# A change to a kernel

A Trainium2 kernel in raw Bass. Each change is traced through the code before it is run; then its result is given, and at the end why.

## The inputs

From the reference program:

~~~python
kernel_name = 'mk_hybrid_d1_jaxref_r8_807b40'
~~~

The reference program's inputs, by name, type and shape:

~~~text
L0_attn_a_x: float32 [2, 2048, 128]
L0_attn_a_w_qkv: float32 [128, 3072]
L0_attn_a_w_conv: float32 [16, 1, 13, 1]
L0_attn_a_w_fc: float32 [1024, 128]
L0_attn_a_b_fc: float32 [128]
L0_attn_b_W_attn: float32 [128, 384]
L0_attn_b_b_attn: float32 [384]
L0_attn_b_W_proj: float32 [128, 128]
L0_attn_b_b_proj: float32 [128]
L0_ffn_w_gate: float32 [352, 128]
L0_ffn_w_up: float32 [352, 128]
L0_ffn_w_down: float32 [128, 352]
~~~

## The kernel

This version passes the check below. Parts that the changes do not touch are left out, as marked.

~~~python
from contextlib import ExitStack
import concourse.bass as bass
from concourse import mybir
F32 = mybir.dt.float32
BF16 = mybir.dt.bfloat16
ALU = mybir.AluOpType
ACT = mybir.ActivationFunctionType
AX = mybir.AxisListType.X
P = 128
B, N = 2, 2048
NT = N // P
TILES = B * NT
H, DH, M = 16, 64, 32
SEG = N // M
HM = H * M
KW = 13
HALO = KW // 2
WO = 114
WI = WO + 2 * HALO
NW = 3
GRP = NW * WO
NG = -(-N // GRP)
NPAD = NG * GRP + 2 * HALO
HG = 4
U = HG * B
CH = H * DH // P
ITERS = 6
F = 352
FK = (P, P, F - 2 * P)
BLK = 16
PN = TILES // 2
QN = TILES // 4
FILL = 4
HB, D = 16, 8
QD = 4
QW = QD * P
RG = 4
HR = HB // RG
VW = D + HR * D
RND = 4194304.0
RND_MIN = RND * (1.0 + 2.0 ** -7)
GATE_BANK, X_BANK, T_BANK, OUT_BANK = 0, 7, 5, 5
FRONT_A, FRONT_B, SCORE_BANK, STATE_BANK, NUM_BANK = 7, 0, 1, 5, 6
TIE = 1.0 - 2.0 ** -23
SQ = (RND / 6.0) ** 0.5
def build(nc, x_d, wqkv_d, wqkvT_d, band_d, wfc_d, bfc_d, wattn_d, battn_d, wproj_d, bproj_d,
          wg_d, wu_d, wd_d, eye_d, scaled_eye_d, tri_d, blockmask_d, headones_d, rowhead_d, valid_d, centre_d, out_d):
    with ExitStack() as ctx:
        def sb(name, shape, dt=F32):
            return ctx.enter_context(nc.sbuf_tensor(name, shape, dt))
        class Signals(dict):
            def __missing__(self, name):
                self[name] = ctx.enter_context(nc.semaphore(name))
                return self[name]
        s = Signals()
        def need(eng, name, value):
            if not (isinstance(value, int) and value <= 0):
                eng.wait_ge(s[name], value)
        X = sb("X", [P, TILES, P])
        eye = sb("eye", [P, P])
# ... lines 61 to 67 left out
        def part(n):
            used[0] += n
            return arena[:, used[0] - n:used[0]]
        AT = arena[:, :].rearrange("p (g n) -> p g n", g=HG)
        XN = part(TILES * P).rearrange("p (t c) -> p t c", c=P)
# ... lines 73 to 77 left out
        XNT = xnt[:, :].rearrange("p (b n) -> p b n", b=B)
        xT = [xnt[:, k * QD * P:(k + 1) * QD * P].rearrange("p (k c) -> p k c", k=QD) for k in range(2)]
# ... lines 80 to 116 left out
        xquant = A1[:, 2 * QD * P:3 * QD * P].rearrange("p (k c) -> p k c", k=QD)
# ... lines 118 to 120 left out
        NWT = 6 * P + F
# ... lines 122 to 143 left out
        xbT, eq, ek, qk = (part(QW) for _ in range(4))
# ... lines 145 to 153 left out
        ps = ctx.enter_context(nc.psum_tensor("ps", [P, 8, 512], F32))
        psf = ps[:, :, :].rearrange("p a b -> p (a b)")
        def banks(k, n, width):
            return psf[:, k * 512:(k + n) * 512].rearrange("p (u n) -> p u n", n=width)
        def ffn_tiles(p, n):
            return p * TILES + n
        def ffn_pairs(p, n):
            return p * PN + n
        def ffn_quads(p, n):
            return p * QN + n
        def up_banks(r):
            return ps[:, 1 + 2 * (r % 2):3 + 2 * (r % 2), 0:F]
        def lin_states(n):
            return n - n // NT if n > 0 else 0
        block = ctx.enter_context(nc.Block())
        @block.sync
        def _(sp):
            xv = x_d.rearrange("b (t p) c -> p (b t) c", p=P)
            for q in range(TILES // QD):
                sp.dma_start(X[:, q * QD:(q + 1) * QD, :], xv[:, q * QD:(q + 1) * QD, :]).then_inc(s[f"x_loaded{q}"], 16)
            sp.wait_ge(s["wn_zeroed"], 1)
            for j, w in enumerate((wg_d, wu_d)):
                sp.dma_start(wn[:, 3 * j * P:(3 * j + 2) * P].rearrange("p (c n) -> p c n", n=P),
                             w[0:2 * P, :].rearrange("(c p) n -> p c n", p=P)).then_inc(s["ffn_loaded"], 16)
                sp.dma_start(wn[0:FK[2], (3 * j + 2) * P:(3 * j + 3) * P], w[2 * P:F, :]).then_inc(s["ffn_loaded"], 16)
            sp.dma_start(wn[:, 6 * P:NWT], wd_d).then_inc(s["ffn_loaded"], 16)
            for t, d in ((eye, eye_d), (kI, scaled_eye_d), (valid, valid_d), (tri, tri_d), (blockmask, blockmask_d),
                         (headones, headones_d), (rowhead, rowhead_d),
                         (centre, centre_d)):
                sp.dma_start(t[tuple(slice(None) for _ in t.shape)], d).then_inc(s["consts_loaded"], 16)
            sp.dma_start(wqkv[:, :], wqkv_d[:, 0:2 * H * DH]).then_inc(s["a_loaded"], 16)
            sp.dma_start(wqkvT, wqkvT_d.rearrange("(c p) n -> p c n", p=P)).then_inc(s["a_loaded"], 16)
            sp.dma_start(wfc[:, :, :], wfc_d.rearrange("(c p) n -> p c n", p=P)).then_inc(s["a_loaded"], 16)
            sp.dma_start(bfc[:, :], bfc_d.rearrange("(a n) -> a n", a=1).to_broadcast([P, P])).then_inc(s["a_loaded"], 16)
            sp.dma_start(band[:, :, :], band_d).then_inc(s["a_loaded"], 16)
            sp.dma_start(wattn[:, :], wattn_d).then_inc(s["b_loaded"], 16)
            for k in range(2):
                sp.dma_start(bias_qk[:, k:k + 1], battn_d[k * P:(k + 1) * P].rearrange("(p a) -> p a", a=1)).then_inc(s["b_loaded"], 16)
            sp.dma_start(bias_v[:, :], battn_d[2 * P:3 * P].rearrange("(a n) -> a n", a=1).to_broadcast([P, P])).then_inc(s["b_loaded"], 16)
            sp.dma_start(wproj[:, :], wproj_d).then_inc(s["b_loaded"], 16)
            sp.dma_start(bproj[:, :], bproj_d.rearrange("(a n) -> a n", a=1).to_broadcast([P, P])).then_inc(s["b_loaded"], 16)
            ov = out_d.rearrange("b (t p) c -> p (b t) c", p=P)
            for k in range(QN):
                sp.wait_ge(s["f_x_done"], ffn_pairs(1, 2 * k + 2))
                sp.dma_start(ov[:, QD * k:QD * (k + 1), :], X[:, QD * k:QD * (k + 1), :]).then_inc(s["stored"], 16)
            sp.wait_ge(s["stored"], 16 * QN)
        @block.gpsimd
        def _(g):
            tt = nc.gpsimd.tensor_tensor
            def blocks(t):
                return t.rearrange("p (k j) -> p k j", j=BLK)
            def ffn(p):
                def scales(name, b, n):
                    g.wait_ge(s[name + "_absmax"], n)
                    nc.gpsimd.tensor_scalar(out=b[:, 2, :], in0=b[:, 0, :], scalar1=1.0 / 6.0, scalar2=1e-12, op0=ALU.mult,
                                            op1=ALU.max).then_inc(s[name + "_scale"], 1)
                def quantise_x(q):
                    n = ffn_quads(p, q)
                    g.wait_ge(s["fx_moved"], n + 1)
                    need(g, "fx_quant", n)
                    tt(out=xgrid, in0=xmoved, in1=xoff[:, :], op=ALU.subtract).then_inc(s["fx_grid"], 1)
                    g.wait_ge(s["fx_grid"], n + 1)
                    need(g, "fx_T", n)
                    tt(out=blocks(xquant.rearrange("p k c -> p (k c)")), in0=blocks(xgrid),
                       in1=xblk[:, 2, :].unsqueeze(2).broadcast_to([P, QD * P // BLK, BLK]), op=ALU.mult).then_inc(s["fx_quant"], 1)
                def quantise_h(r):
                    n, k = ffn_pairs(p, r), r % 2
                    g.wait_ge(s["fh_moved"], n + 1)
                    need(g, "fh_quant", n)
                    tt(out=hgrid, in0=hmoved[k], in1=hoff[k][:, :], op=ALU.subtract).then_inc(s["fh_grid"], 1)
                    g.wait_ge(s["fh_grid"], n + 1)
                    need(g, "fh_T", n - 1)
                    tt(out=blocks(hquant[k].rearrange("p k n -> p (k n)")), in0=blocks(hgrid),
                       in1=hblk[k][:, 2, :].unsqueeze(2).broadcast_to([P, 2 * F // BLK, BLK]), op=ALU.mult).then_inc(s["fh_quant"], 1)
                def residual(r):
                    g.wait_ge(s["f_down_copied"], ffn_pairs(p, r + 1))
                    tt(out=X[:, 2 * r:2 * r + 2, :], in0=X[:, 2 * r:2 * r + 2, :], in1=down[r % 2],
                       op=ALU.add).then_inc(s["f_x_done"], 1)
                for r in range(-FILL, PN + 3):
                    q = (r + FILL) // 2
                    if r % 2 == 0 and q < QN:
                        need(g, "fx_quant", ffn_quads(p, q))
                        scales("fx", xblk, ffn_quads(p, q + 1))
                    if 0 <= r < PN:
                        need(g, "fh_quant", ffn_pairs(p, r - 1))
                        scales("fh", hblk[r % 2], ffn_pairs(p, r + 1))
                    if 0 <= r - 1 < PN:
                        quantise_h(r - 1)
                    if r % 2 and q < QN:
                        quantise_x(q)
                    if p == 0 and 0 <= r - 3 < PN:
                        residual(r - 3)
                    if p == 0 and r >= 6 and r % 2 == 0:
                        layernorm_moments(2, (r - 6) // 2)
                if p == 0:
                    layernorm_moments(2, QN - 1)
            g.memset(wn, 0.0).then_inc(s["wn_zeroed"], 1)
            for b in range(B):
                g.memset(XNT[:, b, 0:HALO], 0.0)
                g.memset(XNT[:, b, HALO + N:NPAD], 0.0)
            for k, c in enumerate((1e-5, -0.5, -1.0, RND * 4.0 / 3.0)):
                g.memset(lnc[:, k:k + 1], c)
# ... lines 256 to 261 left out
            def layernorm_moments(p, q):
                g.wait_ge(s["stats_done"], p * TILES + (q + 1) * QD)
                tiles = slice(q * QD, (q + 1) * QD)
                def const(k):
                    return lnc[:, k:k + 1].broadcast_to([P, QD])
                steps = ((0, mv[:, tiles, 1], const(0), ALU.add), (1, ln[:, 0, tiles], const(1), ALU.pow),
                         (2, mv[:, tiles, 0], const(2), ALU.mult), (3, ln[:, 2, tiles], ln[:, 1, tiles], ALU.mult))
                for k, (o, i0, i1, op) in enumerate(steps):
                    if k in (1, 3):
                        g.wait_ge(s["moment_step"], p * TILES + q * QD + k)
                    tt(out=ln[:, o, tiles], in0=i0, in1=i1, op=op).then_inc(s["moment_step"], 1)
# ... lines 273 to 283 left out
            g.wait_ge(s["xn_done"], TILES)
            tt(out=X[:, :, :], in0=X[:, :, :], in1=bfc[:, :].unsqueeze(1).broadcast_to([P, TILES, P]),
               op=ALU.add).then_inc(s["bfc_added"], 1)
            for k, name in enumerate(("mh_done", "w3_done")):
                g.wait_ge(s[name], 2)
                g.memset(vbd[k], 0.0).then_inc(s["vbd_zeroed"], 1)
            for q in range(QN):
                layernorm_moments(1, q)
            ffn(0)
            def lin_norm(q):
                g.wait_ge(s["moment_step"], 2 * TILES + (q + 1) * QD)
                need(g, "lin_xT_done", q)
                for k in range(QD):
                    t = q * QD + k
                    last = nc.gpsimd.tensor_scalar(out=xb[:, k, :], in0=X[:, t, :], scalar1=rstd[:, t:t + 1],
                                                   scalar2=shift[:, t:t + 1], op0=ALU.mult, op1=ALU.add)
                last.then_inc(s["lin_xb_done"], 1)
                g.wait_ge(s["lin_xb_done"], q + 1)
                tt(out=X[:, q * QD:(q + 1) * QD, :], in0=X[:, q * QD:(q + 1) * QD, :],
                   in1=bproj[:, :].unsqueeze(1).broadcast_to([P, QD, P]), op=ALU.add).then_inc(s["lin_bias_added"], 1)
            def lin_cap(q, t, ready, done):
                g.wait_ge(s[ready], q + 1)
                nc.gpsimd.tensor_scalar(out=t, in0=t, scalar1=1.0, scalar2=0.0, op0=ALU.min, op1=ALU.max).then_inc(s[done], 1)
            def lin_qk(q):
                g.wait_ge(s["lin_kcum_done"], q + 1)
                need(g, "lin_den_done", q)
                tt(out=qk, in0=phq[q % 2], in1=kcum[q % 2], op=ALU.mult).then_inc(s["lin_qk_done"], 1)
            def lin_select(n):
                g.wait_ge(s["lin_raw_copied"], n + 1)
                need(g, "lin_num_done", n - 1)
                nc.gpsimd.affine_select(out=masked[n % 2][:, 8:16, :], in_=raw.rearrange("p (h t) -> p h t", t=P),
                                        pattern=[[0, 8], [1, P]], compare_op=ALU.is_ge, fill=0.0, base=0,
                                        channel_multiplier=-1).then_inc(s["lin_masked_pool"], 1)
            g.wait_ge(s["b_loaded"], 16 * 6)
            lin_norm(0)
            lin_cap(0, eq, "lin_eq_done", "lin_eq_capped")
            lin_cap(0, ek, "lin_ek_done", "lin_ek_capped")
            lin_norm(1)
            lin_qk(0)
            lin_select(0)
            for n in range(TILES):
                q, phase = (n + 1) // QD + 1, (n + 1) % QD
                if n + 1 < TILES:
                    lin_select(n + 1)
                if q < TILES // QD:
                    if phase == 1:
                        lin_cap(q, eq, "lin_eq_done", "lin_eq_capped")
                        lin_cap(q, ek, "lin_ek_done", "lin_ek_capped")
                    if phase == 2:
                        lin_qk(q)
                    if phase == 3 and q + 1 < TILES // QD:
                        lin_norm(q + 1)
                if n % QD == 1 and n > QD:
                    layernorm_moments(3, n // QD - 1)
            layernorm_moments(3, QN - 1)
            ffn(1)
        @block.scalar
        def _(a):
            act = nc.scalar.activation
            def held(name, value):
                a.wait_ge(s[name], value)
                a.nop(nofuse=True)
            for k in range(TILES // 4):
                a.wait_ge(s["xnT_done"], 4 * k + 4)
                b, t = divmod(4 * k, NT)
                act(XNT[:, b, HALO + t * P:HALO + (t + 4) * P], ps[:, k % 2, :], ACT.Copy).then_inc(s["xnT_copied"], 1)
            a.wait_ge(s["w_chain"], 4)
            act(offset[:, 0:NWT], kv[:, 0:NWT], ACT.Abs, scale=RND).then_inc(s["w_abs"], 1)
# ... lines 352 to 394 left out
            def stage_g3(hg):
                act(g3s[:, :, :], G3[:, :, bass.ds(hg * P, P)], ACT.Copy).then_inc(s["g3_staged"], 1)
# ... lines 397 to 416 left out
            def att1_stage(b, i):
                act(xw[:, :], xnt[:, bass.ds(i * GRP + b * NPAD, GRP + 2 * HALO)], ACT.Copy).then_inc(s["xw_staged"], 1)
# ... lines 419 to 422 left out
            def att1_copy(n):
                held("conv_done", n + 1)
                act(AT[:, :, bass.ds(n * GRP, GRP)], ps[:, 4:8, 0:GRP], ACT.Copy).then_inc(s["conv_copied"], 1)
# ... lines 426 to 439 left out
            def ffn(p):
                def normalise(q):
                    n = ffn_quads(p, q)
                    a.wait_ge(s["moment_step"], (p + p + 1) * TILES + (q + 1) * QD)
                    need(a, "fx_moved", n)
                    for k in range(QD):
                        t = q * QD + k
                        last = act(ps[:, X_BANK, k * P:(k + 1) * P], X[:, t, :], ACT.Identity, scale=rstd[:, t:t + 1],
                                   bias=shift[:, t:t + 1])
                    last.then_inc(s["fx_norm"], 1)
                def xT_copy(q):
                    n = ffn_quads(p, q)
                    a.wait_ge(s["fx_T"], n + 1)
                    need(a, "f_up", ffn_tiles(p, (q - 1) * QD))
                    act(xT[q % 2], ps[:, T_BANK, :].rearrange("p (k c) -> p k c", k=QD), ACT.Copy).then_inc(s["fx_T_copied"], 1)
                def silu(t):
                    n = ffn_tiles(p, t)
                    a.wait_ge(s["f_gate"], n + 1)
                    need(a, "f_h", n - 1)
                    act(sil[t % 2], ps[:, GATE_BANK, 0:F], ACT.Silu).then_inc(s["f_silu"], 1)
                def hT_copy(r):
                    n = ffn_pairs(p, r)
                    need(a, "f_down", n - 1)
                    for k in range(2):
                        a.wait_ge(s["fh_T"], 2 * n + k + 1)
                        act(hT[r % 2][:, k, :, :], ps[:, T_BANK + k, 0:3 * P].rearrange("p (c n) -> p c n", c=3),
                            ACT.Copy).then_inc(s["fh_T_copied"], 1)
                def down_copy(r):
                    n = ffn_pairs(p, r)
                    a.wait_ge(s["f_down"], n + 1)
                    need(a, "f_x_done", n - 1)
                    act(down[r % 2], ps[:, T_BANK + 1, 0:2 * P].rearrange("p (k c) -> p k c", k=2), ACT.Copy).then_inc(s["f_down_copied"], 1)
                def offset_x(q):
                    n = ffn_quads(p, q)
                    a.wait_ge(s["fx_ratio"], n + 1)
                    need(a, "fx_grid", n)
                    act(xoff[:, :], ps[:, X_BANK, :], ACT.Abs, scale=RND).then_inc(s["fx_abs"], 1)
                def offset_h(r):
                    n = ffn_pairs(p, r)
                    a.wait_ge(s["fh_ratio"], n + 1)
                    need(a, "fh_grid", n - 1)
                    act(hoff[r % 2][:, :].rearrange("p (k n) -> p k n", k=2), up_banks(r), ACT.Abs, scale=RND).then_inc(s["fh_abs"], 1)
                if p == 1:
                    a.wait_ge(s["lin_x_done"], TILES)
                normalise(0)
                for r in range(-FILL, PN + 3):
                    q = (r + FILL) // 2
                    if 0 <= r - 2 < PN:
                        hT_copy(r - 2)
                    if 0 <= r + 1 < PN:
                        silu(2 * r + 2)
                    if 0 <= r - 2 < PN and p == 0:
                        down_copy(r - 2)
                    if r % 2 == 0 and 0 < q <= QN:
# ... lines 494 to 496 left out
                    if 0 <= r < PN:
                        offset_h(r)
                    if r % 2 == 0 and q < QN:
                        offset_x(q)
                    if r % 2 and q + 1 < QN:
                        normalise(q + 1)
            ffn(0)
            def lin_xbT(q):
                a.wait_ge(s["lin_xT_done"], q + 1)
                need(a, "lin_v_done", q)
                act(xbT, ps[:, FRONT_A, :], ACT.Copy).then_inc(s["lin_xbT_copied"], 1)
            def lin_exps(q):
                a.wait_ge(s["lin_q_done"], q + 1)
                need(a, "lin_phq_done", q)
                act(eq, ps[:, FRONT_B, :], ACT.Exp, bias=bias_qk[:, 0:1]).then_inc(s["lin_eq_done"], 1)
                a.wait_ge(s["lin_k_done"], q + 1)
                need(a, "lin_phk_done", q)
                act(ek, ps[:, FRONT_A, :], ACT.Exp, bias=bias_qk[:, 1:2]).then_inc(s["lin_ek_done"], 1)
            def lin_pk(q):
                a.wait_ge(s["lin_pkT_done"], q + 1)
                need(a, "lin_state_added", lin_states((q - 1) * QD))
                act(pk[q % 2], ps[:, FRONT_A, :].rearrange("p (k c) -> p k c", c=P), ACT.Copy).then_inc(s["lin_pk_copied"], 1)
            def lin_spread(q):
                a.wait_ge(s["lin_rden_done"], q + 1)
                need(a, "lin_rdenT_done", q)
                act(rdenB.rearrange("p (k h i) -> p k h i", k=QD, i=D), rden.unsqueeze(3).broadcast_to([P, QD, HB, D]),
                    ACT.Copy).then_inc(s["lin_rden_spread"], 1)
            def lin_raw(n):
                a.wait_ge(s["lin_s23_done"], n + 1)
                need(a, "lin_masked_pool", n)
                act(raw.rearrange("p (a n) -> p a n", a=2), ps[:, SCORE_BANK + 2:SCORE_BANK + 4, :], ACT.Copy).then_inc(s["lin_raw_copied"], 1)
            def lin_yT(n):
                a.wait_ge(s["lin_num_done"], n + 1)
                need(a, "lin_proj_done", n - 1)
                act(ynT[n % 2], ps[:, NUM_BANK, 0:P], ACT.Copy).then_inc(s["lin_yT_copied"], 1)
            a.wait_ge(s["b_loaded"], 16 * 6)
            lin_xbT(0)
            lin_exps(0)
            lin_pk(0)
            lin_spread(0)
            lin_raw(0)
            lin_xbT(1)
            for n in range(TILES):
                q, phase = (n + 1) // QD + 1, (n + 1) % QD
                if n + 1 < TILES:
                    lin_raw(n + 1)
# ... lines 543 to 546 left out
                        lin_exps(q)
                    if phase == 2:
                        lin_pk(q)
                lin_yT(n)
                if q < TILES // QD and phase == 2:
                    lin_spread(q)
            ffn(1)
        @block.vector
        def _(v):
            tt, ts, stt = nc.vector.tensor_tensor, nc.vector.tensor_scalar, nc.vector.scalar_tensor_tensor
            reduce, copy, recip = nc.vector.tensor_reduce, nc.vector.tensor_copy, nc.vector.reciprocal
            def tile_stats(p, t):
                nc.vector.bn_stats(out=stats[:, t, :], in_=X[:, t, :]).then_inc(s["stats_raw"], 1)
                v.wait_ge(s["stats_raw"], p * TILES + t + 1)
                nc.vector.bn_aggr(out=mv[:, t, :], in_=stats[:, t, :]).then_inc(s["stats_done"], 1)
# ... lines 562 to 574 left out
            def by_block(t):
                return t.rearrange("p (k j) -> p k j", j=BLK)
# ... lines 577 to 672 left out
                def heads(t):
                    return t.rearrange("p (h m) -> p h m", m=M)
                def spread(k, w):
                    return r1[:, k, w * H:(w + 1) * H].unsqueeze(2).broadcast_to([WI, H, M])
# ... lines 677 to 695 left out
            for b in range(B):
                att1(b * NG, 0)
                with v.Fori(1, NG) as i:
                    att1(i + b * NG, i)
            def att_out(n):
                v.wait_ge(s["att_out_done"], n + 1)
                tt(out=X[:, n, :], in0=ps[:, OUT_BANK + n % 2, 0:P], in1=X[:, n, :], op=ALU.add).then_inc(s["att_x_done"], 1)
            v.wait_ge(s["bfc_added"], 1)
            for n in range(TILES):
                att_out(n)
                if n > 0:
                    v.wait_ge(s["att_x_done"], n)
                    tile_stats(1, n - 1)
            v.wait_ge(s["att_x_done"], TILES)
            tile_stats(1, TILES - 1)
            def ffn(p):
                def pair(t):
                    return t.rearrange("p (k n) -> p k n", k=2)
                def blocks(t):
                    return t.rearrange("p k (b j) -> p k b j", j=BLK)
                def inverse(name, b, n):
                    v.wait_ge(s[name + "_scale"], n + 1)
                    recip(out=b[:, 1, :], in_=b[:, 2, :]).then_inc(s[name + "_inverse"], 1)
                def x_blocks():
                    return ps[:, X_BANK:X_BANK + 1, :]
# ... lines 721 to 741 left out
                def gated(t):
                    n = ffn_tiles(p, t)
                    v.wait_ge(s["f_silu"], n + 1)
                    v.wait_ge(s["f_up"], n + 1)
                    up = up_banks(t // 2)[:, t % 2, :]
                    tt(out=up, in0=up, in1=sil[t % 2], op=ALU.mult).then_inc(s["f_h"], 1)
# ... lines 748 to 757 left out
                def move_h(r):
                    n = ffn_pairs(p, r)
                    clamp("fh", hoff[r % 2], n)
                    v.wait_ge(s["fh_offset"], n + 1)
                    need(v, "fh_grid", n - 1)
                    tt(out=pair(hmoved[r % 2]), in0=up_banks(r), in1=pair(hoff[r % 2][:, :]), op=ALU.add).then_inc(s["fh_moved"], 1)
                def residual(r):
                    v.wait_ge(s["f_down"], ffn_pairs(p, r + 1))
                    tt(out=X[:, 2 * r:2 * r + 2, :], in0=ps[:, T_BANK + 1, 0:2 * P].rearrange("p (k c) -> p k c", k=2),
                       in1=X[:, 2 * r:2 * r + 2, :], op=ALU.add).then_inc(s["f_x_done"], 1)
                for r in range(-FILL, PN + (4 if p == 0 else 3)):
                    q = (r + FILL) // 2
                    if 0 <= r < PN:
                        gated(2 * r)
                        gated(2 * r + 1)
                        absmax_h(r)
                    if r % 2 == 0 and q < QN:
# ... lines 775 to 784 left out
                    if p == 0 and 0 <= r - 4 < PN:
                        v.wait_ge(s["f_x_done"], ffn_pairs(p, r - 3))
                        tile_stats(2, 2 * r - 8)
                        tile_stats(2, 2 * r - 7)
                    if 0 <= r < PN:
                        move_h(r)
            ffn(0)
            def lin_phi(q):
                v.wait_ge(s["lin_eq_capped"], q + 1)
                need(v, "lin_qk_done", q - 1)
                stt(out=phq[q % 2], in0=ps[:, FRONT_B, :], scalar=bias_qk[:, 2:3], in1=eq, op0=ALU.add,
                    op1=ALU.max).then_inc(s["lin_phq_done"], 1)
                v.wait_ge(s["lin_ek_capped"], q + 1)
                need(v, "lin_s23_done", (q - 1) * QD)
                stt(out=phk[q % 2], in0=ps[:, FRONT_A, :], scalar=bias_qk[:, 3:4], in1=ek, op0=ALU.add,
                    op1=ALU.max).then_inc(s["lin_phk_done"], 1)
            def lin_scan(q):
                v.wait_ge(s["lin_phk_done"], q + 1)
                need(v, "lin_qk_done", q - 1)
                fresh = q % (NT // QD) == 0
                if not fresh:
                    v.wait_ge(s["lin_kcum_done"], q)
                nc.vector.tensor_tensor_scan(out=kcum[q % 2], data0=one[:, 0:1].broadcast_to([P, QW]), data1=phk[q % 2],
                                             initial=0.0 if fresh else kcum[1 - q % 2][:, QW - 1:QW], op0=ALU.mult,
                                             op1=ALU.add).then_inc(s["lin_kcum_done"], 1)
            def lin_v(q):
                v.wait_ge(s["lin_v_done"], q + 1)
                need(v, "lin_num_done", (q - 1) * QD)
                need(v, "lin_state_added", lin_states((q - 1) * QD))
                tt(out=vbd[q % 2].rearrange("p k (h w) -> p k h w", w=VW)[:, :, :, 0:D],
                   in0=ps[:, FRONT_B, :].rearrange("p (k h j) -> p k h j", k=QD, j=D),
                   in1=bias_v[:, :].rearrange("p (h j) -> p h j", j=D).unsqueeze(1).broadcast_to([P, QD, HB, D]),
                   op=ALU.add).then_inc(s["lin_v_copied"], 1)
            def lin_den(q):
                v.wait_ge(s["lin_den_done"], q + 1)
                ts(out=den, in0=ps[:, FRONT_B, 0:QD * HB].rearrange("p (k h) -> p k h", h=HB), scalar1=1e-6, scalar2=None,
                   op0=ALU.add).then_inc(s["lin_den_copied"], 1)
                v.wait_ge(s["lin_den_copied"], q + 1)
                need(v, "lin_rden_spread", q)
                recip(out=rden, in_=den).then_inc(s["lin_rden_done"], 1)
            def lin_qbd(q):
                v.wait_ge(s["lin_rdenT_done"], q + 1)
                need(v, "lin_num_done", (q - 1) * QD)
                tt(out=qn[q % 2], in0=ps[:, FRONT_A, :], in1=phq[q % 2], op=ALU.mult).then_inc(s["lin_qn_done"], 1)
                v.wait_ge(s["lin_qn_done"], q + 1)
                for h in range(HR):
                    last = ts(out=qbd[q % 2][:, h, :], in0=qn[q % 2], scalar1=rowhead[:, h:h + 1], scalar2=None, op0=ALU.mult)
                last.then_inc(s["lin_qbd_done"], 1)
            def lin_mask(n):
                v.wait_ge(s["lin_s01_done"], n + 1)
                need(v, "lin_num_done", n - 1)
                tt(out=masked[n % 2][:, 0:8, :], in0=psf[:, SCORE_BANK * QW:(SCORE_BANK + 2) * QW].rearrange("p (h t) -> p h t", t=P),
                   in1=tri[:, :].unsqueeze(1).broadcast_to([P, 8, P]), op=ALU.mult).then_inc(s["lin_masked_dve"], 1)
            def lin_state(n):
                v.wait_ge(s["lin_state_added"], lin_states(n + 1))
                need(v, "lin_num_done", n)
                tt(out=state[(n + 1) % 2], in0=ps[:, STATE_BANK, 0:P], in1=blockmask[:, :], op=ALU.mult).then_inc(s["lin_state_copied"], 1)
            def lin_out(n):
                v.wait_ge(s["lin_proj_done"], n + 1)
                v.wait_ge(s["lin_bias_added"], n // QD + 1)
                tt(out=X[:, n, :], in0=ps[:, NUM_BANK, 0:P], in1=X[:, n, :], op=ALU.add).then_inc(s["lin_x_done"], 1)
            def lin_stats(n):
                v.wait_ge(s["lin_x_done"], n + 1)
                tile_stats(3, n)
            v.wait_ge(s["b_loaded"], 16 * 6)
            v.wait_ge(s["vbd_zeroed"], 2)
            ts(out=bias_qk[:, 2:4], in0=bias_qk[:, 0:2], scalar1=1.0, scalar2=None, op0=ALU.add).then_inc(s["lin_bias_qk"], 1)
            v.wait_ge(s["lin_bias_qk"], 1)
            lin_phi(0)
            lin_scan(0)
            lin_v(0)
            lin_den(0)
            lin_qbd(0)
            lin_mask(0)
            for n in range(TILES):
                q, phase = (n + 1) // QD + 1, (n + 1) % QD
                if n > 0:
                    lin_out(n - 1)
                if n + 1 < TILES:
# ... lines 864 to 871 left out
                    lin_scan(q)
                    lin_v(q)
                if (n + 1) % NT:
                    lin_state(n)
                if q < TILES // QD and phase == 2:
                    lin_den(q)
            lin_out(TILES - 1)
            lin_stats(TILES - 1)
            ffn(1)
        @block.tensor
        def _(pe):
            mm, tp = nc.tensor.matmul, nc.tensor.transpose
            pe.wait_ge(s["consts_loaded"], 16 * 8)
            for t in range(TILES):
                pe.wait_ge(s["xn_done"], t + 1)
                k = t // 4
                if t % 4 == 0:
                    need(pe, "xnT_copied", k - 1)
                tp(ps[:, k % 2, (t % 4) * P:(t % 4 + 1) * P], XN[:, t, :], eye[:, :]).then_inc(s["xnT_done"], 1)
            pe.wait_ge(s["w_quant"], 1)
            for g in range(2):
# ... lines 893 to 1030 left out
            for b in range(B):
# ... lines 1032 to 1037 left out
                att1_conv((b + 1) * NG - 1)
            def att_out(n):
                b, t = divmod(n, NT)
                need(pe, "att_x_done", n - 1)
                for g in range(HG):
                    last = mm(ps[:, OUT_BANK + n % 2, 0:P], AT[:, g, b * NG * GRP + t * P:b * NG * GRP + (t + 1) * P], W3[:, B * g + b, :],
                              start=(g == 0), stop=(g == HG - 1))
                last.then_inc(s["att_out_done"], 1)
            pe.wait_ge(s["conv_copied"], 2 * NG)
            for n in range(TILES):
                att_out(n)
            def ffn(p):
                def x_transposes(q, r):
                    n = ffn_quads(p, q)
                    pe.wait_ge(s["fx_quant"], n + 1)
                    need(pe, "fh_T_copied", 2 * ffn_pairs(p, min(max(r - 1, 0), PN)))
                    for k in range(QD):
                        last = tp(ps[:, T_BANK, k * P:(k + 1) * P], xquant[:, k, :], eye[:, :])
                    last.then_inc(s["fx_T"], 1)
                def gate_up(t):
                    n, r = ffn_tiles(p, t), t // 2
                    pe.wait_ge(s["fx_T_copied"], ffn_quads(p, t // QD + 1))
                    need(pe, "f_silu", n)
                    x = xT[t // QD % 2][:, t % QD, :]
                    mm(ps[:, GATE_BANK, 0:F], x, wguT[:, 0:F], start=True, stop=True).then_inc(s["f_gate"], 1)
                    need(pe, "fh_moved", ffn_pairs(p, max(r - 1, 0)))
                    mm(up_banks(r)[:, t % 2, :], x, wguT[:, F:2 * F], start=True, stop=True).then_inc(s["f_up"], 1)
                def h_transposes(r):
                    n = ffn_pairs(p, r)
                    pe.wait_ge(s["fh_quant"], n + 1)
                    need(pe, "fx_T_copied", ffn_quads(p, min((r + 5) // 2, QN)))
                    need(pe, "fh_T_copied", 2 * n)
                    for k in range(2):
                        if k == 1:
                            need(pe, "f_x_done" if p else "f_down_copied", n)
                        for c in range(3):
                            last = tp(ps[0:FK[c], T_BANK + k, c * P:(c + 1) * P], hquant[r % 2][:, k, c * P:c * P + FK[c]], eye[:, :])
                        last.then_inc(s["fh_T"], 1)
                def down_mms(r):
                    n = ffn_pairs(p, r)
                    pe.wait_ge(s["fh_T_copied"], 2 * n + 2)
                    for k in range(2):
                        for c in range(3):
                            last = mm(ps[:, T_BANK + 1, k * P:(k + 1) * P], hT[r % 2][0:FK[c], k, c, :], wdT[0:FK[c], c, :],
                                      start=(c == 0), stop=(c == 2))
                    last.then_inc(s["f_down"], 1)
                for r in range(-FILL, PN + 3):
                    q = (r + FILL) // 2
                    if 0 <= r + 1 < PN:
                        gate_up(2 * r + 2)
                    if 0 <= r - 2 < PN:
                        down_mms(r - 2)
                    if r % 2 == 0 and 0 < q <= QN:
                        x_transposes(q - 1, r)
                    if 0 <= r + 1 < PN:
                        gate_up(2 * r + 3)
                    if 0 <= r - 1 < PN:
                        h_transposes(r - 1)
            pe.wait_ge(s["att_x_done"], TILES)
            ffn(0)
            pe.wait_ge(s["f_x_done"], ffn_pairs(0, PN))
            def lin_transposes(q):
                pe.wait_ge(s["lin_xb_done"], q + 1)
                need(pe, "lin_qn_done", q)
                for k in range(QD):
                    last = tp(ps[:, FRONT_A, k * P:(k + 1) * P], xb[:, k, :], eye[:, :])
                last.then_inc(s["lin_xT_done"], 1)
            def lin_qk_mms(q):
                pe.wait_ge(s["lin_xbT_copied"], q + 1)
                need(pe, "lin_den_copied", q)
                mm(ps[:, FRONT_B, :], wattn[:, 0:P], xbT, start=True, stop=True).then_inc(s["lin_q_done"], 1)
                mm(ps[:, FRONT_A, :], wattn[:, P:2 * P], xbT, start=True, stop=True).then_inc(s["lin_k_done"], 1)
            def lin_v_mms(q):
                pe.wait_ge(s["lin_phq_done"], q + 1)
                for k in range(QD):
                    last = mm(ps[:, FRONT_B, k * P:(k + 1) * P], xbT[:, k * P:(k + 1) * P], wattn[:, 2 * P:3 * P], start=True, stop=True)
                last.then_inc(s["lin_v_done"], 1)
                pe.wait_ge(s["lin_phk_done"], q + 1)
                for k in range(QD):
                    last = tp(ps[:, FRONT_A, k * P:(k + 1) * P], phk[q % 2][:, k * P:(k + 1) * P], eye[:, :])
                last.then_inc(s["lin_pkT_done"], 1)
            def lin_den_mms(q):
                pe.wait_ge(s["lin_qk_done"], q + 1)
                pe.wait_ge(s["lin_v_copied"], q + 1)
                for k in range(QD):
                    last = mm(ps[:, FRONT_B, k * HB:(k + 1) * HB], qk[:, k * P:(k + 1) * P], headones[:, :], start=True, stop=True)
                last.then_inc(s["lin_den_done"], 1)
            def lin_rdenT(q):
                pe.wait_ge(s["lin_rden_spread"], q + 1)
                pe.wait_ge(s["lin_pk_copied"], q + 1)
                for k in range(QD):
                    last = tp(ps[:, FRONT_A, k * P:(k + 1) * P], rdenB[:, k * P:(k + 1) * P], eye[:, :])
                last.then_inc(s["lin_rdenT_done"], 1)
            def lin_scores(n):
                q, k = divmod(n, QD)
                pe.wait_ge(s["lin_qbd_done"], q + 1)
                need(pe, "lin_masked_dve", n)
                for r in range(RG):
                    if r == 2:
                        need(pe, "lin_raw_copied", n)
                    last = mm(ps[:, SCORE_BANK + r, :].rearrange("p (h t) -> p h t", t=P), phk[q % 2][32 * r:32 * r + 32, k * P:(k + 1) * P],
                              qbd[q % 2][32 * r:32 * r + 32, :, k * P:(k + 1) * P], start=True, stop=True)
                    if r == 1:
                        last.then_inc(s["lin_s01_done"], 1)
                last.then_inc(s["lin_s23_done"], 1)
# ... lines 1143 to 1162 left out
                mm(ps[:, STATE_BANK, 0:P], pk[q % 2][:, k, :], vbd[q % 2][:, k, :].rearrange("p (h w) -> p h w", w=VW)[:, :, 0:D],
                   start=n % NT == 0, stop=True, skip_group_check=True).then_inc(s["lin_state_added"], 1)
            def lin_proj(n):
                pe.wait_ge(s["lin_yT_copied"], n + 1)
                mm(ps[:, NUM_BANK, 0:P], ynT[n % 2], wproj[:, :], start=True, stop=True).then_inc(s["lin_proj_done"], 1)
            pe.wait_ge(s["b_loaded"], 16 * 6)
            lin_transposes(0)
            lin_qk_mms(0)
            lin_v_mms(0)
            lin_den_mms(0)
            lin_rdenT(0)
            lin_scores(0)
            lin_transposes(1)
            for n in range(TILES):
                q, phase = (n + 1) // QD + 1, (n + 1) % QD
                front = q < TILES // QD
                if n + 1 < TILES:
                    lin_scores(n + 1)
                if front and phase == 0:
                    lin_transposes(q)
# ... lines 1183 to 1188 left out
                lin_attend(n)
                if (n + 1) % NT:
                    lin_state_mm(n)
                if front and phase == 2:
                    lin_den_mms(q)
                lin_proj(n)
            pe.wait_ge(s["lin_x_done"], TILES)
            ffn(1)
_OUT = (B, N, P)
def kernel(**inputs):
    import numpy as np
    import concourse.bacc as bacc
    from concourse.bass_utils import run_bass_kernel_spmd
    w = {k: np.ascontiguousarray(a) for k, a in inputs.items()}
    qkv = w["L0_attn_a_w_qkv"]
    taps = w["L0_attn_a_w_conv"].reshape(H, KW)
    band = np.zeros((WI, H, WO), taps.dtype)
    for t in range(KW):
        for m in range(WO):
            band[m + t, :, m] = taps[:, t]
    eye = np.eye(P, dtype=np.float32)
    token = np.arange(NG * NW)[None, :] * WO - HALO + np.arange(WI)[:, None]
    blockmask = np.kron(np.eye(HB), np.ones((D, D)))
    headones = np.kron(np.eye(HB), np.ones((D, 1)))
    rowhead = np.tile(np.kron(np.eye(HR), np.ones((D, 1))), (RG, 1))
    arrays = {
        "x": w["L0_attn_a_x"], "wqkv": qkv, "wqkvT": np.ascontiguousarray(qkv.T), "band": band,
        "wfc": w["L0_attn_a_w_fc"], "bfc": w["L0_attn_a_b_fc"], "wattn": w["L0_attn_b_W_attn"],
        "battn": w["L0_attn_b_b_attn"], "wproj": w["L0_attn_b_W_proj"], "bproj": w["L0_attn_b_b_proj"],
        "wg": w["L0_ffn_w_gate"], "wu": w["L0_ffn_w_up"], "wd": w["L0_ffn_w_down"], "eye": eye,
        "scaled_eye": np.stack([7 * eye, 15 * eye, 13 * eye], axis=1),
        "tri": np.triu(np.ones((P, P), np.float32)), "blockmask": blockmask.astype(np.float32),
        "headones": headones.astype(np.float32), "rowhead": rowhead.astype(np.float32),
        "centre": np.eye(WI, WO, -HALO, dtype=np.float32),
        "valid": ((token >= 0) & (token < N)).astype(np.float32),
    }
    nc = bacc.Bacc("TRN2", target_bir_lowering=False, num_devices=1)
    args = {f"{k}_d": nc.dram_tensor(f"in_{k}", a.shape, mybir.dt.from_np(a.dtype), kind="ExternalInput").ap()
            for k, a in arrays.items()}
    out = nc.dram_tensor("out", _OUT, F32, kind="ExternalOutput").ap()
    build(nc, out_d=out, **args)
    r = run_bass_kernel_spmd(nc, [{f"in_{k}": a for k, a in arrays.items()}], core_ids=[0])
    return r.results[0]["out"]
~~~

## The check

Each version is built for the chip and then run in the instruction-level simulator with its race detector on. The run must end, and the outputs must be finite and agree with the reference within bounds. A version can fail by a data race, a semaphore race, a deadlock, NaN or inf, wrong values, a read of memory that it has not written, or a refusal by the build. The simulator fills memory that was never written with NaN and refuses most reads of bytes that still belong to an earlier tile.

## Change 1, to the kernel above

~~~diff
--- before.py
+++ after.py
@@ -41,6 +41,8 @@
 RND_MIN = RND * (1.0 + 2.0 ** -7)
 GATE_BANK, X_BANK, T_BANK, OUT_BANK = 0, 7, 5, 5
 FRONT_A, FRONT_B, SCORE_BANK, STATE_BANK, NUM_BANK = 7, 0, 1, 5, 6
+ATT_FILL = {13: -4, 19: -3, 25: -2, 31: -1}
+LIN_FILL = {27: -4, 28: -3, 29: -2, 30: -1}
 TIE = 1.0 - 2.0 ** -23
 SQ = (RND / 6.0) ** 0.5
 def build(nc, x_d, wqkv_d, wqkvT_d, band_d, wfc_d, bfc_d, wattn_d, battn_d, wproj_d, bproj_d,
@@ -161,6 +163,8 @@
             return p * PN + n
         def ffn_quads(p, n):
             return p * QN + n
+        def x_bank(q):
+            return T_BANK if q > 0 else GATE_BANK
         def up_banks(r):
             return ps[:, 1 + 2 * (r % 2):3 + 2 * (r % 2), 0:F]
         def lin_states(n):
@@ -229,7 +233,7 @@
                     g.wait_ge(s["f_down_copied"], ffn_pairs(p, r + 1))
                     tt(out=X[:, 2 * r:2 * r + 2, :], in0=X[:, 2 * r:2 * r + 2, :], in1=down[r % 2],
                        op=ALU.add).then_inc(s["f_x_done"], 1)
-                for r in range(-FILL, PN + 3):
+                def step(r):
                     q = (r + FILL) // 2
                     if r % 2 == 0 and q < QN:
                         need(g, "fx_quant", ffn_quads(p, q))
@@ -245,8 +249,7 @@
                         residual(r - 3)
                     if p == 0 and r >= 6 and r % 2 == 0:
                         layernorm_moments(2, (r - 6) // 2)
-                if p == 0:
-                    layernorm_moments(2, QN - 1)
+                return step
             g.memset(wn, 0.0).then_inc(s["wn_zeroed"], 1)
             for b in range(B):
                 g.memset(XNT[:, b, 0:HALO], 0.0)
@@ -287,9 +290,7 @@
             for k, name in enumerate(("mh_done", "w3_done")):
                 g.wait_ge(s[name], 2)
                 g.memset(vbd[k], 0.0).then_inc(s["vbd_zeroed"], 1)
-            for q in range(QN):
-                layernorm_moments(1, q)
-            ffn(0)
+            step0, step1 = ffn(0), ffn(1)
             def lin_norm(q):
                 g.wait_ge(s["moment_step"], 2 * TILES + (q + 1) * QD)
                 need(g, "lin_xT_done", q)
@@ -315,12 +316,24 @@
                                         pattern=[[0, 8], [1, P]], compare_op=ALU.is_ge, fill=0.0, base=0,
                                         channel_multiplier=-1).then_inc(s["lin_masked_pool"], 1)
             g.wait_ge(s["b_loaded"], 16 * 6)
-            lin_norm(0)
-            lin_cap(0, eq, "lin_eq_done", "lin_eq_capped")
-            lin_cap(0, ek, "lin_ek_done", "lin_ek_capped")
-            lin_norm(1)
-            lin_qk(0)
+            for n in range(TILES):
+                if n % QD == 0 and n > 0:
+                    layernorm_moments(1, n // QD - 1)
+                if n in ATT_FILL:
+                    step0(ATT_FILL[n])
+            layernorm_moments(1, QN - 1)
+            for r in range(PN + 3):
+                step0(r)
+                if r == 12:
+                    lin_norm(0)
+                if r == 15:
+                    lin_cap(0, eq, "lin_eq_done", "lin_eq_capped")
+                    lin_cap(0, ek, "lin_ek_done", "lin_ek_capped")
+                if r == 16:
+                    lin_norm(1)
+                    lin_qk(0)
             lin_select(0)
+            layernorm_moments(2, QN - 1)
             for n in range(TILES):
                 q, phase = (n + 1) // QD + 1, (n + 1) % QD
                 if n + 1 < TILES:
@@ -335,8 +348,11 @@
                         lin_norm(q + 1)
                 if n % QD == 1 and n > QD:
                     layernorm_moments(3, n // QD - 1)
+                if n in LIN_FILL:
+                    step1(LIN_FILL[n])
             layernorm_moments(3, QN - 1)
-            ffn(1)
+            for r in range(PN + 3):
+                step1(r)
         @block.scalar
         def _(a):
             act = nc.scalar.activation
@@ -451,7 +467,7 @@
                     n = ffn_quads(p, q)
                     a.wait_ge(s["fx_T"], n + 1)
                     need(a, "f_up", ffn_tiles(p, (q - 1) * QD))
-                    act(xT[q % 2], ps[:, T_BANK, :].rearrange("p (k c) -> p k c", k=QD), ACT.Copy).then_inc(s["fx_T_copied"], 1)
+                    act(xT[q % 2], ps[:, x_bank(q), :].rearrange("p (k c) -> p k c", k=QD), ACT.Copy).then_inc(s["fx_T_copied"], 1)
                 def silu(t):
                     n = ffn_tiles(p, t)
                     a.wait_ge(s["f_gate"], n + 1)
@@ -479,11 +495,10 @@
                     a.wait_ge(s["fh_ratio"], n + 1)
                     need(a, "fh_grid", n - 1)
                     act(hoff[r % 2][:, :].rearrange("p (k n) -> p k n", k=2), up_banks(r), ACT.Abs, scale=RND).then_inc(s["fh_abs"], 1)
-                if p == 1:
-                    a.wait_ge(s["lin_x_done"], TILES)
-                normalise(0)
-                for r in range(-FILL, PN + 3):
+                def step(r):
                     q = (r + FILL) // 2
+                    if r == -FILL:
+                        normalise(0)
                     if 0 <= r - 2 < PN:
                         hT_copy(r - 2)
                     if 0 <= r + 1 < PN:
@@ -500,7 +515,8 @@
                         offset_x(q)
                     if r % 2 and q + 1 < QN:
                         normalise(q + 1)
-            ffn(0)
+                return step
+            step0, step1 = ffn(0), ffn(1)
             def lin_xbT(q):
                 a.wait_ge(s["lin_xT_done"], q + 1)
                 need(a, "lin_v_done", q)
@@ -530,10 +546,18 @@
                 need(a, "lin_proj_done", n - 1)
                 act(ynT[n % 2], ps[:, NUM_BANK, 0:P], ACT.Copy).then_inc(s["lin_yT_copied"], 1)
             a.wait_ge(s["b_loaded"], 16 * 6)
-            lin_xbT(0)
-            lin_exps(0)
-            lin_pk(0)
-            lin_spread(0)
+            for r in ATT_FILL.values():
+                step0(r)
+            for r in range(PN + 3):
+                step0(r)
+                if r == 14:
+                    lin_xbT(0)
+                if r == 15:
+                    lin_exps(0)
+                if r == 16:
+                    lin_pk(0)
+                if r == 17:
+                    lin_spread(0)
             lin_raw(0)
             lin_xbT(1)
             for n in range(TILES):
@@ -550,7 +574,12 @@
                 lin_yT(n)
                 if q < TILES // QD and phase == 2:
                     lin_spread(q)
-            ffn(1)
+                if n in LIN_FILL:
+                    if LIN_FILL[n] == -FILL:
+                        a.wait_ge(s["lin_qn_done"], QN)
+                    step1(LIN_FILL[n])
+            for r in range(PN + 3):
+                step1(r)
         @block.vector
         def _(v):
             tt, ts, stt = nc.vector.tensor_tensor, nc.vector.tensor_scalar, nc.vector.scalar_tensor_tensor
@@ -700,14 +729,6 @@
             def att_out(n):
                 v.wait_ge(s["att_out_done"], n + 1)
                 tt(out=X[:, n, :], in0=ps[:, OUT_BANK + n % 2, 0:P], in1=X[:, n, :], op=ALU.add).then_inc(s["att_x_done"], 1)
-            v.wait_ge(s["bfc_added"], 1)
-            for n in range(TILES):
-                att_out(n)
-                if n > 0:
-                    v.wait_ge(s["att_x_done"], n)
-                    tile_stats(1, n - 1)
-            v.wait_ge(s["att_x_done"], TILES)
-            tile_stats(1, TILES - 1)
             def ffn(p):
                 def pair(t):
                     return t.rearrange("p (k n) -> p k n", k=2)
@@ -765,7 +786,7 @@
                     v.wait_ge(s["f_down"], ffn_pairs(p, r + 1))
                     tt(out=X[:, 2 * r:2 * r + 2, :], in0=ps[:, T_BANK + 1, 0:2 * P].rearrange("p (k c) -> p k c", k=2),
                        in1=X[:, 2 * r:2 * r + 2, :], op=ALU.add).then_inc(s["f_x_done"], 1)
-                for r in range(-FILL, PN + (4 if p == 0 else 3)):
+                def step(r):
                     q = (r + FILL) // 2
                     if 0 <= r < PN:
                         gated(2 * r)
@@ -788,7 +809,8 @@
                         tile_stats(2, 2 * r - 7)
                     if 0 <= r < PN:
                         move_h(r)
-            ffn(0)
+                return step
+            step0, step1 = ffn(0), ffn(1)
             def lin_phi(q):
                 v.wait_ge(s["lin_eq_capped"], q + 1)
                 need(v, "lin_qk_done", q - 1)
@@ -850,11 +872,27 @@
             v.wait_ge(s["vbd_zeroed"], 2)
             ts(out=bias_qk[:, 2:4], in0=bias_qk[:, 0:2], scalar1=1.0, scalar2=None, op0=ALU.add).then_inc(s["lin_bias_qk"], 1)
             v.wait_ge(s["lin_bias_qk"], 1)
-            lin_phi(0)
-            lin_scan(0)
-            lin_v(0)
-            lin_den(0)
-            lin_qbd(0)
+            v.wait_ge(s["bfc_added"], 1)
+            for n in range(TILES):
+                att_out(n)
+                if n > 0:
+                    v.wait_ge(s["att_x_done"], n)
+                    tile_stats(1, n - 1)
+                if n in ATT_FILL:
+                    step0(ATT_FILL[n])
+            v.wait_ge(s["att_x_done"], TILES)
+            tile_stats(1, TILES - 1)
+            for r in range(PN + 4):
+                step0(r)
+                if r == 15:
+                    lin_phi(0)
+                if r == 16:
+                    lin_scan(0)
+                    lin_v(0)
+                if r == 17:
+                    lin_den(0)
+                if r == 18:
+                    lin_qbd(0)
             lin_mask(0)
             for n in range(TILES):
                 q, phase = (n + 1) // QD + 1, (n + 1) % QD
@@ -875,9 +913,12 @@
                     lin_state(n)
                 if q < TILES // QD and phase == 2:
                     lin_den(q)
+                if n in LIN_FILL:
+                    step1(LIN_FILL[n])
             lin_out(TILES - 1)
             lin_stats(TILES - 1)
-            ffn(1)
+            for r in range(PN + 3):
+                step1(r)
         @block.tensor
         def _(pe):
             mm, tp = nc.tensor.matmul, nc.tensor.transpose
@@ -1043,16 +1084,13 @@
                     last = mm(ps[:, OUT_BANK + n % 2, 0:P], AT[:, g, b * NG * GRP + t * P:b * NG * GRP + (t + 1) * P], W3[:, B * g + b, :],
                               start=(g == 0), stop=(g == HG - 1))
                 last.then_inc(s["att_out_done"], 1)
-            pe.wait_ge(s["conv_copied"], 2 * NG)
-            for n in range(TILES):
-                att_out(n)
             def ffn(p):
                 def x_transposes(q, r):
                     n = ffn_quads(p, q)
                     pe.wait_ge(s["fx_quant"], n + 1)
                     need(pe, "fh_T_copied", 2 * ffn_pairs(p, min(max(r - 1, 0), PN)))
                     for k in range(QD):
-                        last = tp(ps[:, T_BANK, k * P:(k + 1) * P], xquant[:, k, :], eye[:, :])
+                        last = tp(ps[:, x_bank(q), k * P:(k + 1) * P], xquant[:, k, :], eye[:, :])
                     last.then_inc(s["fx_T"], 1)
                 def gate_up(t):
                     n, r = ffn_tiles(p, t), t // 2
@@ -1081,7 +1119,7 @@
                             last = mm(ps[:, T_BANK + 1, k * P:(k + 1) * P], hT[r % 2][0:FK[c], k, c, :], wdT[0:FK[c], c, :],
                                       start=(c == 0), stop=(c == 2))
                     last.then_inc(s["f_down"], 1)
-                for r in range(-FILL, PN + 3):
+                def step(r):
                     q = (r + FILL) // 2
                     if 0 <= r + 1 < PN:
                         gate_up(2 * r + 2)
@@ -1093,9 +1131,8 @@
                         gate_up(2 * r + 3)
                     if 0 <= r - 1 < PN:
                         h_transposes(r - 1)
-            pe.wait_ge(s["att_x_done"], TILES)
-            ffn(0)
-            pe.wait_ge(s["f_x_done"], ffn_pairs(0, PN))
+                return step
+            step0, step1 = ffn(0), ffn(1)
             def lin_transposes(q):
                 pe.wait_ge(s["lin_xb_done"], q + 1)
                 need(pe, "lin_qn_done", q)
@@ -1166,13 +1203,31 @@
                 pe.wait_ge(s["lin_yT_copied"], n + 1)
                 mm(ps[:, NUM_BANK, 0:P], ynT[n % 2], wproj[:, :], start=True, stop=True).then_inc(s["lin_proj_done"], 1)
             pe.wait_ge(s["b_loaded"], 16 * 6)
-            lin_transposes(0)
-            lin_qk_mms(0)
-            lin_v_mms(0)
-            lin_den_mms(0)
-            lin_rdenT(0)
+            pe.wait_ge(s["conv_copied"], 2 * NG)
+            for n in range(TILES):
+                att_out(n)
+                if n in ATT_FILL:
+                    step0(ATT_FILL[n])
+            for r in range(PN + 3):
+                if r < 2:
+                    pe.wait_ge(s["att_x_done"], TILES - 1 + r)
+                step0(r)
+                if r == 13:
+                    pe.wait_ge(s["fx_moved"], ffn_quads(0, QN))
+                    lin_transposes(0)
+                if r == 14:
+                    pe.wait_ge(s["f_silu"], ffn_tiles(0, TILES))
+                    lin_qk_mms(0)
+                if r == 15:
+                    lin_v_mms(0)
+                if r == 16:
+                    lin_den_mms(0)
+                if r == 17:
+                    lin_rdenT(0)
+            pe.wait_ge(s["fh_moved"], ffn_pairs(0, PN))
             lin_scores(0)
             lin_transposes(1)
+            pe.wait_ge(s["f_down_copied"], PN)
             for n in range(TILES):
                 q, phase = (n + 1) // QD + 1, (n + 1) % QD
                 front = q < TILES // QD
@@ -1192,8 +1247,12 @@
                 if front and phase == 2:
                     lin_den_mms(q)
                 lin_proj(n)
-            pe.wait_ge(s["lin_x_done"], TILES)
-            ffn(1)
+                if n in LIN_FILL:
+                    step1(LIN_FILL[n])
+            for r in range(PN + 3):
+                if r == 1:
+                    pe.wait_ge(s["lin_x_done"], TILES)
+                step1(r)
 _OUT = (B, N, P)
 def kernel(**inputs):
     import numpy as np
~~~

### Trace

1. Hunks in order.
- Constants: `ATT_FILL`, `LIN_FILL`; new `x_bank(q)` (q = 0 gives bank 0, otherwise bank 5).
- Pool: `ffn` returns `step`. `layernorm_moments(1, ...)`, steps -4..-1 and the lin prologue are interleaved. `layernorm_moments(2, 7)` now follows `lin_select(0)`. `step1` is entered at n = 27..30.
- Scalar: `xT_copy` reads `x_bank(q)`; `normalise(0)` moves into step -4; the `lin_x_done` wait goes; a `lin_qn_done` wait enters at n = 27; prologue pieces run at r = 14..17.
- Vector: the `att_out` loop moves and takes steps; prologue pieces run at r = 15..18; `step1` is entered at n = 27..30.
- Tensor: `x_transposes` targets `x_bank(q)`; the `att_x_done`, `f_x_done` and `lin_x_done` gates are replaced by narrower ones; steps run inside both tile loops.

2. Constants: TILES = 32, QD = 4, PN = 16, QN = 8. `range(PN + 3)` is r = 0..18 and vector's `range(PN + 4)` is 0..19. Together with -4..-1 each engine keeps its former step count. The Pool moments inside steps run at r = 6, 8, .., 18 for q = 0..6, and q = 7 comes after the loop.

3. Does the attention interleaving deadlock? Scalar's `normalise(0)` needs `moment_step` 36, from Pool's q = 0 call at n = 4, which needs vector tiles 0..3. Vector reaches step -4 only at n = 13. Pool at n = 16 needs `stats_done` 48, covering tiles up to 15, later than vector's n = 13 step. PE reaches `x_transposes(0, -2)` at n = 25, behind Pool's step -3 at n = 19. Nothing printed closes a cycle. Interiors such as `ratio_x` and `move_x` are left out.

4. Do attention banks meet? `att_out` alternates banks 5 and 6. Normalised x uses bank 7 and the first transposes use bank 0. At n = 31 `gate_up(0)` overwrites bank 0 after `pe.wait_ge(s["fx_T_copied"], ffn_quads(p, t // QD + 1))`, value 1. Its up output and that of `gate_up(1)` go to banks 1 and 2. At r = 0, bank 5 is written after `att_x_done` 31, which covers tile 30. At r = 1, bank 6 can be used after 32. The two waits close both.

5. Does the prologue at the tail of `ffn(0)` deadlock? Pool r = 12 `lin_norm(0)` needs `moment_step` 68, produced at r = 6. PE r = 13 transposes; scalar r = 14 copies; PE r = 14 makes q and k; scalar r = 15 exponentiates; Pool r = 15 caps; vector r = 15 forms phi; PE r = 15 makes v and pkT; vector r = 16 scans; Pool r = 16 does `lin_qk(0)`; PE r = 16 makes den; vector r = 17, scalar r = 17 and PE r = 17 finish rdenT; vector r = 18 makes qbd. The FFN steps beside them need only equal or earlier steps: `down_mms(14)` at PE r = 16 needs `fh_T_copied` 30, from scalar r = 16. Vector r = 19 needs `f_x_done` 16, from Pool r = 18. Then `lin_select(0)` can complete before `layernorm_moments(2, 7)`. No cycle.

6. Banks in that tail. Bank 7 goes to transposes after `fx_moved` 8. Bank 0 goes to q after `f_silu` 32. Banks 1..4 go to scores after `fh_moved` 16, and banks 5 and 6 to the tile loop after `f_down_copied` 16. Each takeover has a wait.

7. Arena aliasing: `AT` covers the arena, and PE reads it until n = 31, while x-side FFN buffers are written from n = 13. Most allocations are left out, so whether these overlap cannot be settled. The first lin arena buffer seen, `xbT`, is written at scalar r = 14, after attention.

8. Second FFN, bank 7: scalar at n = 27 waits `lin_qn_done` 8, after the last vector read of FRONT_A. Bank 0: the quad 7 denominator was read before the rden, spread, rdenT, qn chain, and x quantisation follows that wait. Both ordered. Bank 5 at r = 0 needs `fx_quant` 10, whose last vector producer sits behind the last state copy, `lin_state(30)`. If that move happens only at step -2 (n = 29), the ordering would rest on omitted lines. Bank 6 is guarded by `lin_x_done` 32 at r = 1.

9. Second FFN, banks 1 and 2. PE iteration n = 30 issues, in order, `lin_scores(31)`, `lin_attend(30)`, `lin_state_mm(30)`, `lin_proj(30)` and `step1(-1)`. `lin_scores(31)` writes 512 columns in each of banks 1..4. `step1(-1)` runs `gate_up(0)` and `gate_up(1)`. With r = 0, `up_banks(0)` is banks 1 and 2, columns 0..351. Who still reads there? Vector's `lin_mask(31)`: `in0=psf[:, SCORE_BANK * QW:(SCORE_BANK + 2) * QW]`, exactly banks 1 and 2. Its completion is `lin_masked_dve` 32.

10. Does a wait on PE cover that 32? `gate_up(0)` waits `fx_T_copied` 9 (from the first x quad), `need(f_silu, 32)` and `need(fh_moved, 16)`; the last two were met in `ffn(0)`. `gate_up(1)` needs `f_silu` 33: scalar's silu of tile 0, which depends on the gate bank and not the mask. `lin_scores(31)` waits only `lin_masked_dve` 31. `lin_proj(30)` waits `lin_yT_copied` 31; scalar runs `lin_raw(31)` before `lin_yT(30)`, so banks 3 and 4 gain an order. That chain says nothing of vector's mask. Even a wait on `lin_out(29)` would precede mask 31, since vector begins n = 30 with `lin_out(n - 1)`.

11. Could the hidden `lin_attend(30)` supply it? Its operand is masked tile 30, whose count is 31. The waits in it are not shown, but its data gives no need for tile 31. The former `pe.wait_ge(s["lin_x_done"], TILES)` did cover mask 31; it now stands at r = 1, after banks 1 and 2 are overwritten. The Trainium skill's PSUM page says engines must be semaphore-guarded per bank and quadrant, and that a TensorE write against a VectorE read raises a collision.

12. Forecast: the early `gate_up(0)`/`gate_up(1)` at n = 30 is unordered against the read by `lin_mask(31)` in banks 1 and 2, so a data race is expected. The remaining doubt is hidden waits in `lin_attend` or `lin_state_mm`. The arena overlap of step 7 would be another race, met earlier if it exists.

Verdict before the run: it fails with a data race (chance of passing: 29 in 100).

### Result

The version failed with a data race.

~~~text
PsumBankConflict: PSUM bank conflict (core 0): PE WRITE(ps) and the earlier DVE READ(ps) both use PSUM bank 1, partitions 0-31, and nothing orders them: the earlier instruction is DVE instruction #909 and engine PE is only synchronized with DVE instructions through #908.
Prior Instruction I-4030 : DVE TensorTensor wait:S[lin_num_done]>=30 out=[dt.float32@arena_set+9728:[[16416, 128], [1, 1024]]] in=[dt.float32@ps_set+512:[[4096, 128], [1, 1024]], dt.float32@tri_set:[[128, 128], [0, 8], [1, 128]]] op=AluOpType.mult  update:S[lin_masked_dve]++1
Current Instruction I-7384 :  PE Matmult wait:S[fh_moved]>=16 out=[dt.float32@ps_set+512:[[4096, 128], [1, 352]]] in=[dt.float32@wguT_set+352:[[704, 128], [1, 352]], dt.float32@xnt_set:[[4128, 128], [1, 128]]] start_tensor_calc=True stop_tensor_calc=True tile_size=(128, 128) tile_position=(0, 0)  update:S[f_up]++1
~~~

## Trying a fix

Steps 9 to 11 found this fault: I-4030, DVE #909, is `lin_mask(31)`; I-7384 is `gate_up(0)`'s up matmul, 352 columns in bank 1. PE knows DVE only through #908. PE needs `lin_masked_dve` 32 before `step1(-1)`, which also protects bank 2.

~~~diff
--- before.py
+++ after.py
@@ -1249,4 +1249,6 @@
                 lin_proj(n)
                 if n in LIN_FILL:
+                    if LIN_FILL[n] == -1:
+                        pe.wait_ge(s["lin_masked_dve"], TILES)
                     step1(LIN_FILL[n])
             for r in range(PN + 3):
~~~

Count 32 is the completion of `lin_mask(31)`, so both up matmuls follow its reads of banks 1 and 2. That mask needs `lin_s01_done` 32, issued earlier in PE's n = 30, and `lin_num_done` 30, so no cycle is expected. Banks 3 and 4 are ordered through `lin_yT_copied` 31. A later race in bank 5 or an aliased arena buffer could have been hidden, since left-out lines decide both; a pass is still more likely. Chance of passing: 77 in 100.

The patched version passed the check.

The run bears out that the wait for 32 orders the up matmuls of `step1(-1)` behind `lin_mask(31)`; the patched version was not run on a chip. This cures the fault and keeps `30: -1`. It gives up the overlap of the mask with that step, including the bank 0 gate matmuls, which did not need the wait. No run tested the other moved gates alone, and bank 5 at r = 0 still rests on left-out lines.

## Why change 1 failed

The deciding rule comes from the Trainium skill's PSUM page and the simulator's message: two engines on one bank and quadrant must be ordered. Before the change, `pe.wait_ge(s["lin_x_done"], TILES)` stood ahead of all of `ffn(1)` and protected banks 1 and 2; the change moved it to r = 1.

On a chip. By that page a chip is harmed too: overlap raises `PSUM_COLLISION` and spoils the read, and an earlier matmul replaces the scores.

The trace in hindsight. Steps 9 to 11 decided it and hold on the pair, the banks and the missing count 32. A phrase of step 10 is false: "`lin_scores(31)` waits only `lin_masked_dve` 31"; it also waits `lin_qbd_done` 8 and `lin_raw_copied` 31, neither of which covers mask 31. Step 7 (`AT` against FFN buffers) and step 8 (bank 5) rested on left-out lines; the patched version keeps both placements, and the simulator reports no race there. Step 12's doubt about hidden waits in `lin_attend` or `lin_state_mm` is settled by the message: PE was synchronised only through #908.

To carry over. When a phase gate is moved later and work of the next phase is pulled into the previous loop, recount, for each bank that this work touches, the semaphore value of the last access by another engine, including accesses for tile n + 1 issued one iteration ahead. Compare it with what the waits already made by the engine that does the work put in order, directly or through another engine.
